# A change to a kernel

A Trainium2 kernel in raw Bass. Each change is traced through the code before it is run; then its result is given, and at the end why.

## The inputs

From the reference program:

~~~python
kernel_name = 'mk_vit_tower_d1_tok_img256_r4_30f2f9'
~~~

The reference program's inputs, by name, type and shape:

~~~text
x: float32 [4, 64, 64, 64]
L0_tok_qkv_w: float32 [192, 64]
L0_tok_qkv_b: float32 [192]
L0_tok_proj_w: float32 [64, 64]
L0_tok_proj_b: float32 [64]
L0_attn_W_dbc: float32 [64, 48]
L0_attn_W_dt: float32 [16, 64]
L0_attn_b_dt: float32 [64]
L0_attn_A_log: float32 [64, 16]
L0_attn_D: float32 [64]
L0_ffn_router_w: float32 [32, 64]
L0_ffn_router_b: float32 [32]
L0_ffn_W1: float32 [32, 64, 16]
L0_ffn_b1: float32 [32, 16]
L0_ffn_W2: float32 [32, 16, 64]
L0_ffn_b2: float32 [32, 64]
~~~

## The kernel

This version passes the check below. Parts that the changes do not touch are left out, as marked.

~~~python
from contextlib import ExitStack
import concourse.bass as bass
from concourse import mybir
F32 = mybir.dt.float32
I32 = mybir.dt.int32
BF16 = mybir.dt.bfloat16
ALU = mybir.AluOpType
ACT = mybir.ActivationFunctionType
AX = mybir.AxisListType
P = 128
C = 64
NH, HD = 8, 8
SIDE = 64
L = SIDE * SIDE
BATCH = 4
HALVES = 2
SLOTS = BATCH * L // P
# ... lines 18 to 20 left out
NS = 16
RANK = 16
NE, HID = 32, 16
# ... lines 24 to 27 left out
TAIL = 64
BLK = 504
BLOCKS = (L - TAIL) // BLK
# ... lines 31 to 42 left out
K_END = K_WIN + 2
def vit_layer(nc, x, qkv_w, qkv_b, proj_w, proj_b, w_dbc, w_dt, b_dt, a_log, d_skip,
              router_w, router_b, w1, b1, w2, b2, consts, out):
    ctx = ExitStack()
    with ctx:
        def sb(name, shape, dt=F32):
            return ctx.enter_context(nc.sbuf_tensor(name, shape, dt))
        def sem(name):
            return ctx.enter_context(nc.semaphore(name))
        psum = ctx.enter_context(nc.psum_tensor("psum", [P, 8, 512], F32))
        banks = [psum[:, i, :] for i in range(8)]
        kc = sb("kc", [P, K_END])
        h_all = sb("h_all", [P, SLOTS, C])
# ... lines 56 to 62 left out
        bias_col = sb("bias_col", [P, 1])
# ... lines 64 to 66 left out
        d_col = sb("d_col", [P, 1])
        a_neg = sb("a_neg", [P, NS])
# ... lines 69 to 74 left out
        moe = dict(w1x=sb("w1x", [P, NE, HID]), w2x=sb("w2x", [P, 4, C]), b1c=sb("b1c", [P, 4]),
                   b2p=sb("b2p", [96, C], BF16), b2r=sb("b2r", [96, C]), rw=sb("rw", [NE, 2, C]),
                   rwx=sb("rwx", [P, 2, NE]), rb_row=sb("rb_row", [P, NE]))
        with ExitStack() as stages:
            work = stages.enter_context(nc.sbuf_tensor("work", [P, 9168], F32))
# ... lines 80 to 141 left out
            with nc.Block() as block:
                @block.sync
                def _(sp):
                    sp.dma_start(kc[:, :], consts).then_inc(kc_in, 16)
# ... lines 146 to 156 left out
                    rw, rb_row, b1c, b2r, w1x, w2x = (moe[n] for n in ("rw", "rb_row", "b1c", "b2r", "w1x", "w2x"))
# ... lines 158 to 160 left out
                    sp.dma_start(rb_row[:, :], router_b.partition_broadcast(P)).then_inc(moe_in, 16)
# ... lines 162 to 166 left out
                    for d in range(2):
                        sp.dma_start(w1x[64 * d:64 * d + 64, :, :], w1.rearrange("e d h -> d e h")).then_inc(moe_in, 16)
                    sp.dma_start(w2x[:, :, :], w2.rearrange("(g e) h d -> (e h) g d", g=4)).then_inc(moe_in, 16)
# ... lines 170 to 177 left out
                def _(act):
# ... lines 179 to 187 left out
                    for n in range(0, 8, 2):
                        copy_x(act, act.activation, n, ACT.Copy).then_inc(x_even, 1)
                    act.wait_ge(bias_ready, 1)
                    for m in range(32):
                        dst, psum_in, bias, scale = copy_qk(act, m, m % 2)
                        act.activation(dst, psum_in, ACT.Identity, bias=bias, scale=scale).then_inc(qk_act, 1)
                        if m in TURN_AT:
                            copy_x(act, act.activation, TURN_AT[m], ACT.Copy).then_inc(x_even, 1)
                        if m == 20:
                            act.wait_ge(scan_in, 16 * 9)
                            act.activation(a_neg[:, :], a_neg[:, :], ACT.Exp).then_inc(a_done, 1)
# ... lines 199 to 202 left out
                def _(pool):
# ... lines 204 to 213 left out
                    for qk in range(2):
                        for eta in range(2):
# ... lines 216 to 222 left out
                            pool.tensor_tensor(dst[0], part(w_qkv_t), trig(K_COSR), ALU.mult).then_inc(rot_made, 1)
                            pool.tensor_tensor(dst[1], part(w_swap), trig(K_SINR), ALU.mult).then_inc(rot_made, 1)
# ... lines 225 to 233 left out
                            pool.sem_inc(rot_ready, 1)
# ... lines 235 to 247 left out
                def _(pe):
# ... lines 249 to 272 left out
                    pe.transpose(banks[2][:, P + C:2 * P], praw[:, :, :], kc[0:C, 0:C]).then_inc(wt_done, 1)
# ... lines 274 to 319 left out
                def _(dve):
# ... lines 321 to 339 left out
                    for qk in range(2):
                        rb_cos = psum[:, 1, 16 * qk + 16:16 * qk + 24]
                        dve.tensor_scalar(rb_cos, kc[:, K_COSC:K_COSC + 8], bqk[:, qk:qk + 1],
                                          SCALE if qk == 0 else 1.0, ALU.mult, ALU.mult).then_inc(prep, 1)
                    for qk in range(2):
                        rb_cos = psum[:, 1, 16 * qk + 16:16 * qk + 24]
                        dve.wait_ge(prep, 4 + qk)
                        dve.scalar_tensor_tensor(rbias[:, qk, :], kc[:, K_SINC:K_SINC + 8], bqk_swap[:, qk:qk + 1], rb_cos,
                                                 ALU.mult, ALU.add).then_inc(prep, 1)
                    dve.wait_ge(prep, 7)
                    dve.sem_inc(bias_ready, 1)
# ... lines 351 to 361 left out
                    for r in range(2):
                        q = slice(64 * r, 64 * r + 64)
                        dve.scalar_tensor_tensor(w_out[q, r, C:P], w_mean[q, :].broadcast_to([C, C]), 1.0 / C,
                                                 banks[2][q, 3 * C:4 * C], ALU.mult, ALU.add).then_inc(w_out_set, 1)
                    dve.wait_ge(bias_done, 1)
                    dve.tensor_copy(bias_col[:, :], banks[3][:, C:C + 1])
                    dve.tensor_reduce(nmean[:, :], banks[3][:, 0:C], AX.X, ALU.add, negate=True).then_inc(mean_done, 1)
                    dve.wait_ge(mean_done, 1)
                    dve.scalar_tensor_tensor(bias_c[:, :], nmean[:, :].broadcast_to([P, C]), 1.0 / C, banks[3][:, 0:C],
                                             ALU.mult, ALU.add).then_inc(mean_done, 1)
                    for m in range(32):
                        dst, psum_in, bias, scale = copy_qk(dve, m, 1 - m % 2)
                        dve.tensor_scalar(dst, psum_in, scale, bias, ALU.mult, ALU.add).then_inc(qk_dve, 1)
# ... lines 375 to 379 left out
                        if m == 24:
# ... lines 381 to 386 left out
                            dve.tensor_scalar(a_neg[:, :], a_neg[:, :], -1.0, None, ALU.mult).then_inc(a_done, 1)
# ... lines 388 to 408 left out
def mask_qk(pool, t, i):
    kc, raw = t["kc"], t["raw"]
# ... lines 411 to 417 left out
def attention(t, sem, take):
    kc, h_all, xT, qkT, u_all, banks, psum = (t[n] for n in ("kc", "h_all", "xT", "qkT", "u_all", "banks", "psum"))
# ... lines 420 to 451 left out
    def live(i, lag):
        return 0 <= i - lag < QUADS
    def first(i, lag=0):
        return i - lag <= 0
    def run_sp(sp, ahead):
        def body(i, par):
            if live(i, -1) and i >= 1:
                sp.wait_ge(k_masked, i)
                sp.wait_ge(q_masked, i)
                fetch_qk(sp, t, i + 1)
            if live(i, 0) and i >= 1:
                sp.wait_ge(v_done, i * 2)
                fetch_x(sp, t, i)
        steps(sp, body, ahead)
    def run_pool(pool, ahead):
        pool.memset(mhalf[:, :], -0.5).then_inc(power_set, 1)
        pool.wait_ge(power_set, 1)
        def body(i, par):
            if live(i, 3):
                pool.wait_ge(var_done, i - 2)
                pool.tensor_tensor(rstd[:, :], var[:, :], mhalf[:, :], ALU.pow).then_inc(rstd_done, 1)
                pool.wait_ge(rstd_done, i - 2)
                if not first(i, 3):
                    pool.wait_ge(u_turned, i - 3)
                pool.tensor_tensor(xh[:, :, :], xc[:, 1 - par, :, :],
                                   rstd[:, :].unsqueeze(2).broadcast_to([P, 4, C]), ALU.mult
                                   ).then_inc(xh_done, 1)
            if live(i, 2):
                pool.wait_ge(xc_done, i - 1)
                pool.tensor_tensor(xc[:, par, :, :], xc[:, par, :, :],
                                   bias_c[:, :].unsqueeze(1).broadcast_to([P, 4, C]), ALU.add).then_inc(xc_biased, 1)
                pool.wait_ge(xc_biased, i - 1)
                if not first(i, 2):
                    pool.wait_ge(ssum_done, i - 2)
                pool.tensor_tensor(sq[:, :, :], xc[:, par, :, :], xc[:, par, :, :], ALU.mult
                                   ).then_inc(sq_done, 1)
            if live(i, -2) and i >= -1:
                pool.wait_ge(qk_staged[par], (i + 2) // 2 * 128 + 128)
                pool.wait_ge(scores_done, i * 4 + 8)
                mask_qk(pool, t, i + 2)
        steps(pool, body, ahead)
    def run_pe(pe, ahead):
# ... lines 494 to 571 left out
        def body(i, par):
            if live(i, -1):
                scores(i + 1)
            if live(i, 4):
                turn_u(i - 4, i)
            if live(i, 0):
                turn(i, 1)
            if live(i, 1):
                turn_o(i - 1)
            if live(i, 0):
                products(i, par, 0)
                products(i, par, 1)
            if live(i, -1):
                values(i + 1)
            if live(i, 1):
                project(i - 1)
            if live(i, -1):
                turn(i + 1, 0)
        steps(pe, body, ahead)
    def run_act(act, ahead, amid):
        def exps(i, f):
            act.wait_ge(low_done, i * 2 + (f + 1))
            act.activation(prob[:, f], prob[:, f], ACT.Exp).then_inc(prob_done, 1)
        def copy_t(i, f):
            for half in range(2):
# ... lines 597 to 599 left out
                act.activation(prob_t[:, f, 4 * half:4 * half + 4, :].rearrange("p j q -> p (j q)"),
                               banks[4 + half][:, :], ACT.Copy).then_inc(prob_t_done, 1)
# ... lines 602 to 610 left out
        def copy_o(i):
# ... lines 612 to 614 left out
            act.activation(o_t[:, :], banks[7][:, 0:2 * P], ACT.Copy).then_inc(o_copied, 1)
        projected = banks[7].rearrange("p (s o d) -> p s o d", s=4, o=2)
        act.wait_ge(ones_set, 2)
        def body(i, par):
            if live(i, 4):
                act.wait_ge(u_turned, i - 3)
                j = i - 4
                at = ORDER[j] // 2 * 512 + ORDER[j] % 2 * 32
                act.activation(raster(u_all, at), banks[6][:, 0:256].rearrange(
                    "p (k r x) -> p k r x", k=2, r=8), ACT.Copy).then_inc(u_copied, 1)
            if live(i, 0):
                copy_t(i, 1)
            if live(i, 1):
                copy_o(i - 1)
            amid(i)
            if live(i, -1):
                exps(i + 1, 0)
                copy_v(i + 1, 1 - par)
                exps(i + 1, 1)
                copy_t(i + 1, 0)
            if live(i, 1):
                act.wait_ge(proj_done, i)
                if not first(i, 2):
                    act.wait_ge(xh_done, i - 2)
                act.activation(xc[:, 1 - par, :, :], projected[:, :, 1, :], ACT.Copy).then_inc(xc_done, 1)
                act.activation(h_all[:, bass.ds(ORDER[i - 1] * 4, 4), :], projected[:, :, 0, :], ACT.Copy
                               ).then_inc(h_done, 1)
        steps(act, body, ahead)
    def run_dve(dve, ahead):
# ... lines 644 to 662 left out
        def body(i, par):
            if live(i, -1):
                lower(i + 1, 0)
                lower(i + 1, 1)
            if live(i, 0):
                normalise(i)
            if live(i, 2):
                dve.wait_ge(sq_done, i - 1)
                dve.tensor_reduce(ssum[:, :], sq[:, :, :], AX.X, ALU.add).then_inc(ssum_done, 1)
                dve.wait_ge(ssum_done, i - 1)
                dve.tensor_scalar(var[:, :], ssum[:, :], 1.0 / C, LN_EPS, ALU.mult, ALU.add
                                  ).then_inc(var_done, 1)
# ... lines 675 to 677 left out
def raster(arr, at):
    a = arr[:, bass.ds(at, 7 * SIDE + 32)]
    return bass.AP(tensor=a.tensor, offset=a.offset, ap=[list(a.ap[0]), [16, 2], [SIDE, 8], [1, 16]],
                   dep_tracking_offset=a.dep_tracking_offset)
def carve(work, start=0):
# ... lines 683 to 694 left out
def both_stages(nc, block, ctx, t, work):
    w1x, w2x, b1c, b2p, b2r, rwx, rb_row, rw = (
        t[n] for n in ("w1x", "w2x", "b1c", "b2p", "b2r", "rwx", "rb_row", "rw"))
    kc, psum, u, y, du, later, w_delta, wd, b_col, d_col, bias_col, a_neg = (
        t[n] for n in ("kc", "psum", "u", "y", "du", "later", "w_delta", "wd", "b_col", "d_col", "bias_col", "a_neg"))
    ident = kc[:, K_IDENT:K_IDENT + P]
    def sb(name, shape, dt=F32):
        return ctx.enter_context(nc.sbuf_tensor(name, shape, dt))
    def sem(name):
        return ctx.enter_context(nc.semaphore(name))
# ... lines 705 to 708 left out
    STEP = 1024
    CH = HALVES * L // STEP
# ... lines 711 to 713 left out
    eps = sb("eps", [P, 1])
    alive = sb("alive", [P, 2 * NS])
    alive_n = sb("alive_n", [1, 2 * NS + 1], I32)
    a_n = sb("a_n", [P, 1])
    RING = 3
# ... lines 719 to 725 stand in the diff
    CHUNK = ((0, 3), (0, 2), (0, 1), (1, 3), (1, 2), (0, 0), (1, 1), (1, 0))
    Z_BANK = (0, 2, 0, 5, 2, 0, 5, 2)
    WIDE_BANK = (7, 5, 6, 7, 5, 6, 7, 5)
    wide = flat[:, 0:2 * NS * P].rearrange("p (n a t) -> p n a t", a=2, t=TAIL)
# ... lines 730 to 733 left out
    u_tail, later_tail, du_tail, y_tail = (
        buf[:, :].rearrange("p (a t) -> p a t", a=2)[:, :, L - TAIL:L] for buf in (u, later, du, y))
    def chunk(k):
        return CHUNK[k][0] * L + CHUNK[k][1] * STEP
# ... lines 738 to 751 left out
    delta_done, suffix_done, du_pool = sem("delta_done"), sem("suffix_done"), sem("du_pool")
    rmin_done, alive_done, count_done, flag_done = sem("rmin_done"), sem("alive_done"), sem("count_done"), sem("flag_done")
    wide_set, tail_bc = sem("wide_set"), sem("tail_bc")
    tail_cum, tail_ln, tail_rec = sem("tail_cum"), sem("tail_ln"), sem("tail_rec")
    tail_du, tail_term, tail_sum, tail_gain = sem("tail_du"), sem("tail_term"), sem("tail_sum"), sem("tail_gain")
    tail_prod, tail_acc, tail_y, y_tail_set = sem("tail_prod"), sem("tail_acc"), sem("tail_y"), sem("y_tail_set")
    y_set, w_zeroed, w_made, rep_staged = sem("y_set"), sem("w_zeroed"), sem("w_made"), sem("rep_staged")
    b_done, c_done, cum_done, lnc_done, rec_done = (
# ... lines 760 to 765 stand in the diff
        eng.wait_ge(flag_done, 2)
        def load(n):
            return eng.value_load(alive_n[0:1, n:n + 1], min_val=0, max_val=P)
        return [(load(n), load(n + NS)) for n in range(SLOW)], load(2 * NS)
    def skip(eng, mine, have, n):
        if not (isinstance(have, int) and have == 0):
            eng.wait_ge(mine[-1], have)
        for s in mine:
            eng.sem_inc(s, n)
    def rest(eng, mine, some, start, full, near, none=lambda states: None):
        with eng.If(some > 0):
            with eng.Fori(SLOW, NS) as n:
# ... lines 778 to 780 left out
                with eng.If(is_far > 0):
                    full(n)
                with eng.Else():
                    with eng.If(is_near > 0):
                        skip(eng, mine, n * BLOCKS, BLOCKS - 1)
# ... lines 786 to 798 left out
    def _(pe):
        def z(k):
            pe.wait_ge(u_copied, QUADS if CHUNK[k][0] else QUADS // 2)
            if k in (2, 4, 5, 6, 7):
                pe.wait_ge(delta_done, {2: 1, 4: 2, 5: 3, 6: 4, 7: 5}[k])
# ... lines 804 to 807 left out
        def spread(p):
            if 3 <= p < 7:
                pe.wait_ge(tail_term, p - 2)
            if p == 7:
                pe.wait_ge(tail_gain, 1)
            pe.matmul(psum[:, WIDE_BANK[p], :], same[:, :], flat[:, p * PIECE:p * PIECE + PIECE],
                      start=True, stop=True).then_inc(tail_bc, 1)
# ... lines 815 to 826 left out
        pe.transpose(psum[:, 7, 0:NE], rw[:, :, :], kc[0:NE, 0:NE]).then_inc(rw_turned, 1)
# ... lines 828 to 838 left out
        pe.wait_ge(delta_done, 7)
        for p in range(1, 3):
            spread(p)
        alive_of, some = flags(pe)
        for p in range(3, 8):
            spread(p)
        def body(q, blk, wb, wc):
            if not (isinstance(q, int) and q == 0):
                pe.wait_ge(term_done, q)
            else:
                pe.wait_ge(delta_done, CH)
                pe.wait_ge(w_made, 8)
            for k, w, done in ((0, wb, b_done), (2, wc, c_done)):
                if k == 2 and not (isinstance(q, int) and q == 0):
                    pe.wait_ge(out_done, q)
                for half in range(HALVES):
                    m = pe.matmul(psum[:, k + half, 0:BLK], w[:, :],
                                  u[:, half * L + blk * BLK:half * L + blk * BLK + BLK], start=True, stop=True)
                m.then_inc(done, 1)
# ... lines 858 to 862 left out
        mine = (b_done, c_done)
# ... lines 864 to 891 left out
    def _(act):
        def below(k):
            act.wait_ge(z_done, k + 1)
            b = Z_BANK[k]
            act.activation(tmp(k), psum[:, b:b + 2, :].rearrange("p b n -> p (b n)"), ACT.Relu,
                           bias=knee_b[:, 0:1], scale=-1.0).then_inc(below_done, 1)
        def grown(k):
            act.wait_ge(below_done, k + 1)
            act.activation(tmp(k), tmp(k), ACT.Exp, scale=-1.0, bias=knee[:, 0:1]).then_inc(e_done, 1)
        def logged(k):
            act.wait_ge(e_done, k + 1)
            act.activation(tmp(k), tmp(k), ACT.Ln, bias=1.0).then_inc(ln_done, 1)
# ... lines 904 to 929 left out
        for m in range(2):
            k = slice(m * 1024, m * 1024 + 1024)
            act.wait_ge(tail_arg, m + 1)
            act.activation(tail_a[:, k], tail_a[:, k], ACT.Exp).then_inc(tail_cum, 1)
            act.wait_ge(tail_cum, m + 1)
            act.activation(tail_b[:, k], tail_a[:, k], ACT.Ln, bias=eps[:, 0:1]).then_inc(tail_ln, 1)
        for k in range(7, CH):
# ... lines 937 to 940 left out
        act.activation(tail_b[:, :], tail_b[:, :], ACT.Exp, scale=-1.0).then_inc(tail_rec, 1)
        def exponent(q, blk, r, scale):
            if isinstance(q, int) and q == 0:
                act.wait_ge(suffix_done, CH)
                act.wait_ge(tail_bc, 2)
            if isinstance(q, int) and q == 1:
                act.wait_ge(tail_bc, 6)
            if not (isinstance(q, int) and q < RING):
                act.wait_ge(ratio_done, q - (RING - 1))
                act.wait_ge(sum_done, q - (RING - 2))
            act.activation(cums[r], block_of(later, blk), ACT.Exp, scale=scale).then_inc(cum_done, 1)
        def logarithm(q, r):
            act.wait_ge(cum_done, q + 1)
            if isinstance(q, int) and q == 0:
# ... lines 955 to 969 stand in the diff
            for k in range(BLOCKS):
                if k < BLOCKS - 1:
                    exponent(q + (k + 1), k + 1, (r + k + 1) % RING, scale)
# ... lines 973 to 1004 stand in the diff
                skip(act, mine, BLOCKS + 1, BLOCKS - 1)
            with act.Else():
                skip(act, mine, BLOCKS, BLOCKS)
# ... lines 1008 to 1014 stand in the diff
    @block.gpsimd
    def _(pool):
        pool.memset(ones[:, :], 1.0).then_inc(const_set, 1)
        pool.memset(eps[:, :], SCAN_EPS).then_inc(const_set, 1)
# ... lines 1019 to 1031 left out
        pool.tensor_copy(b2p[:, :], b2r[:, :]).then_inc(b2_split, 1)
        pool.wait_ge(b2_split, 1)
        done = 1
        for j in range(1, 3):
            for k in range(j, 3):
                q = slice(32 * k, 32 * k + 32)
                pool.tensor_tensor(b2r[q, :], b2r[q, :], b2p[q, :], ALU.subtract).then_inc(b2_split, 1)
                done += 1
                pool.wait_ge(b2_split, done)
                pool.tensor_copy(b2p[q, :], b2r[q, :]).then_inc(b2_split, 1)
# ... lines 1042 to 1048 left out
        pool.memset(later[:, L - 1:L], 0.0).then_inc(last_set, 1)
        pool.memset(later[:, 2 * L - 1:2 * L], 0.0).then_inc(last_set, 1)
# ... lines 1051 to 1055 left out
        def tail_argument(m):
# ... lines 1057 to 1059 left out
            pool.tensor_tensor(tail_a[:, m * 1024:m * 1024 + 1024].rearrange("p (n a t) -> p n a t", a=2, t=TAIL),
                               a_neg[:, m * 8:m * 8 + 8].unsqueeze(2).unsqueeze(3).broadcast_to(wide_t),
                               later_tail.unsqueeze(1).broadcast_to(wide_t), ALU.mult).then_inc(tail_arg, 1)
        def times_u(k):
            pool.wait_ge(suffix_done, k + 1)
            pool.tensor_tensor(du[:, part(k)], du[:, part(k)], u[:, part(k)], ALU.mult).then_inc(du_pool, 1)
        def tail_times(j):
            pool.wait_ge(tail_ln, j // 2 + 1)
            pool.wait_ge(du_pool, 4)
            pool.tensor_tensor(tail_a[:, piece(j)].rearrange("p (n a t) -> p n a t", a=2, t=TAIL),
                               tail_a[:, piece(j)].rearrange("p (n a t) -> p n a t", a=2, t=TAIL),
                               du_tail.unsqueeze(1).broadcast_to([P, 4, 2, TAIL]), ALU.mult).then_inc(tail_du, 1)
# ... lines 1072 to 1082 left out
        mine = (duc_done, y_added)
        alive_of, some = flags(pool)
        times_u(6)
        times_u(7)
        def duc(q, blk, r):
            pool.wait_ge(lnc_done, q + 1)
            pool.wait_ge(du_pool, CH)
# ... lines 1090 to 1099 stand in the diff
            pool.tensor_tensor(tail_a[:, piece(j)], tail_a[:, piece(j)], tail_b[:, piece(j)], ALU.mult
# ... lines 1101 to 1122 stand in the diff
            for k in range(BLOCKS - 1):
                duc(BLOCKS + k + 1, k + 1, (BLOCKS + k + 1) % RING)
                add(BLOCKS + k, k)
            add(2 * BLOCKS - 1, BLOCKS - 1)
        with pool.Else():
            with pool.If(alive_of[1][1] > 0):
                duc(BLOCKS, BLOCKS - 1, BLOCKS % RING)
                kept_back()
                add(BLOCKS, BLOCKS - 1)
                pool.wait_ge(duc_done, BLOCKS + 1)
# ... lines 1133 to 1138 stand in the diff
                pool.wait_ge(s, n * BLOCKS)
            pool.wait_ge(tail_y, n * 2 + 1)
            pool.tensor_copy(a_n[:, :], a_neg[:, bass.ds(n, 1)]).then_inc(rep_staged, 1)
            pool.wait_ge(rep_staged, n * 5 + 1)
# ... lines 1143 to 1148 left out
        def full(n):
            for k in range(BLOCKS):
                duc(n * BLOCKS + k, k, k % RING)
                add(n * BLOCKS + k, k)
        def near(n):
            duc(n * BLOCKS + (BLOCKS - 1), BLOCKS - 1, (BLOCKS - 1) % RING)
            add(n * BLOCKS + (BLOCKS - 1), BLOCKS - 1)
        pool.sem_inc(rep_staged, SLOW * 5)
        rest(pool, mine, some, start, full, near)
    @block.vector
    def _(dve):
        dve.memset(knee[:, :], KNEE).then_inc(knee_set, 1)
        dve.memset(rwx[:, :, :], 0.0).then_inc(rwx_zeroed, 1)
        dve.tensor_scalar(knee_b[:, :], b_col[:, :], -1.0, KNEE, ALU.mult, ALU.add).then_inc(knee_set, 1)
        def delta(k):
# ... lines 1164 to 1167 left out
            dve.scalar_tensor_tensor(du[:, part(k)], psum[:, b:b + 2, :].rearrange("p b n -> p (b n)"), b_col[:, 0:1],
                                     tmp(k), ALU.add, ALU.max).then_inc(delta_done, 1)
        def suffix(k):
            dve.wait_ge(delta_done, k + 1)
# ... lines 1172 to 1174 left out
            first = 0.0
            if CHUNK[k][1] < 3:
                dve.wait_ge(suffix_done, ahead_of(k) + 1)
                first = later[:, chunk(k) + STEP - 1:chunk(k) + STEP]
            dve.tensor_tensor_scan(backwards(later, at - 1, n), unit.to_broadcast([P, n]), backwards(du, at, n),
                                   first, ALU.mult, ALU.add).then_inc(suffix_done, 1)
        def tail_times_b(j):
            dve.wait_ge(tail_bc, j + 1)
# ... lines 1183 to 1191 left out
        def tail_times_c(j):
            dve.wait_ge(tail_bc, j + 5)
            dve.wait_ge(tail_rec, 1)
            dve.tensor_tensor(tail_b[:, piece(j)], tail_b[:, piece(j)], psum[:, WIDE_BANK[j + 4], :], ALU.mult
                              ).then_inc(tail_gain, 1)
# ... lines 1197 to 1208 left out
        dve.memset(segments.rearrange("p (r t) -> p r t", t=TAIL)[:, :, 0], 0.0).then_inc(seg_set, 1)
        for k in range(1, 3):
            delta(k)
            suffix(k)
        dve.tensor_tensor(wide[:, :, 0], u_tail[:, 0].unsqueeze(1).broadcast_to([P, 2 * NS, TAIL]),
# ... lines 1214 to 1220 stand in the diff
            dve.tensor_scalar(low[:, m:m + 1], later[:, last:last + 1], later[:, L + last:L + last + 1], None,
                              ALU.min).then_inc(rmin_done, 1)
        dve.wait_ge(rmin_done, 2)
        dve.tensor_tensor(decay, a_neg[:, :].unsqueeze(1).broadcast_to([P, 2, NS]),
                          low.unsqueeze(2).broadcast_to([P, 2, NS]), ALU.mult).then_inc(rmin_done, 1)
# ... lines 1226 to 1232 left out
        for b in range(2):
            q = slice(64 * b, 64 * b + 64)
            dve.tensor_copy(rwx[q, b, :], psum[q, 7, 0:NE]).then_inc(rw_read, 1)
# ... lines 1236 to 1248 left out
        suffix(7)
        tail_times_b(2)
        tail_times_b(3)
        for j in range(4):
# ... lines 1253 to 1259 stand in the diff
            dve.tensor_tensor(a, a, psum[:, 0:2, 0:BLK], ALU.mult).then_inc(term_done, 1)
            dve.wait_ge(term_done, q + 1)
            for half in range(HALVES):
                first = 0.0 if fresh else cums[(r - 1) % RING][:, half, BLK - 1:BLK]
# ... lines 1264 to 1277 stand in the diff
                body(q + k, (r + k) % RING, k == 0)
        def carry(n, r):
            dve.wait_ge(tail_y, n * 2 + 1)
            for half in range(HALVES):
                g = tail_b[:, n * P + half * TAIL:n * P + half * TAIL + TAIL] if isinstance(n, int) else (
# ... lines 1283 to 1311 stand in the diff
            dve.wait_ge(rep_staged, n * 5 + 5)
        def full(n):
            whole(n * BLOCKS)
            carry(n, (BLOCKS - 1) % RING)
        def near(n):
            body(n * BLOCKS + (BLOCKS - 1), (BLOCKS - 1) % RING, True)
            carry(n, (BLOCKS - 1) % RING)
        rest(dve, mine, some, start, full, near, lambda states: dve.sem_inc(tail_y, 2 * states))
        dve.wait_ge(tail_acc, 1)
        dve.wait_ge(tail_y, 2 * NS + 1)
        dve.tensor_copy(y_tail, carried).then_inc(y_tail_set, 1)
        dve.wait_ge(y_tail_set, 1)
        dve.tensor_tensor(y_tail, y_tail, psum[:, 7, 0:P].rearrange("p (a t) -> p a t", a=2), ALU.add
# ... lines 1325 to 1328 left out
def store_quad(eng, out, src, i, done, parts=(0, 1, 2, 3)):
    at = i // 2 * 512 + i % 2 * 32 + i // 16 * L
    flat = out.rearrange("b t d -> (b t) d")
    for n in parts:
        k, b2 = n // 2, n % 2
        a = flat[bass.ds(at + (k * 16 + b2 * L), 1), :]
        dst = bass.AP(tensor=a.tensor, offset=a.offset, ap=[[SIDE * C, 8], [C, 16], [1, C]],
# ... lines 1336 to 1343 stand in the diff
    def sem(name):
        return ctx.enter_context(nc.semaphore(name))
# ... lines 1346 to 1351 stand in the diff
    sq = sb("m_sq", [P, 4, C])
    ssum = sb("m_ssum", [P, 4])
    var = sb("m_var", [P, 4])
# ... lines 1355 to 1362 left out
    mark = sb("mark", [P, 4, 3, NE], BF16)
    mark_t = sb("mark_t", [96, 2, 2 * P], BF16)
    hid = sb("hid", [P, 4, 4 * P])
# ... lines 1366 to 1371 stand in the diff
    x_turned, x_copied, logits_done, lg_done = sem("m_x_turned"), sem("m_x_copied"), sem("logits_done"), sem("lg_done")
    best_done, eq_done, rank_done, chosen = sem("best_done"), sem("eq_done"), sem("rank_done"), sem("chosen")
    mark_turned, mark_act, mark_dve = sem("mark_turned"), sem("mark_act"), sem("mark_dve")
# ... lines 1375 to 1382 left out
    def steps(eng, body):
        for i in range(-2, LAST + 1):
            body(i)
    def live(i, lag):
        return not isinstance(i, int) or 0 <= i - lag < QUADS
    def first(i, lag=0):
        return isinstance(i, int) and i - lag <= 0
    with nc.Block() as block:
# ... lines 1391 to 1394 left out
                store_quad(sp, out, out_st[:, i % 2], i, stored[i % 2], (0, 1) if i == QUADS - 1 else (0, 1, 2, 3))
            for par in range(2):
                sp.wait_ge(stored[par], QUADS // 2 * 64)
# ... lines 1398 to 1408 stand in the diff
                pool.tensor_tensor(sq[:, :, :], xc[:, :, :], xc[:, :, :], ALU.mult).then_inc(sq_done, 1)
                pool.wait_ge(var_done, i + 1)
                pool.tensor_tensor(rstd[:, :], var[:, :], mhalf[:, :], ALU.pow).then_inc(rstd_done, 1)
                pool.wait_ge(rstd_done, i + 1)
                if not first(i):
                    pool.wait_ge(x_turned, i)
                pool.tensor_tensor(xh[:, :, :], xc[:, :, :], rstd[:, :].unsqueeze(2).broadcast_to([P, 4, C]),
                                   ALU.mult).then_inc(xh_done, 1)
            steps(pool, body)
        @block.tensor
        def _(pe):
# ... lines 1420 to 1424 left out
            def x_part(i, g, b, start):
                q = slice(64 * b, 64 * b + 64)
                for c in range(2):
                    m = pe.matmul(psum[64 * c:64 * c + 64, HID_BANK[g], 256 * b:256 * b + 256],
                                  w1x[q, g * 8 + 4 * c:g * 8 + 4 * c + 4, :],
# ... lines 1430 to 1432 left out
            def body(i):
# ... lines 1434 to 1468 left out
                if live(i, -1):
                    pe.wait_ge(y_staged, i + 2)
# ... lines 1471 to 1476 left out
                    m.then_inc(y_turned, 1)
# ... lines 1478 to 1484 left out
                if live(i, 1):
                    pe.wait_ge(x_copied, i)
                    for k in range(2):
                        m = pe.matmul(psum[:, 1, 256 + k * 2 * NE:256 + k * 2 * NE + 2 * NE], x_t[:, (i - 1) % 2, k, :],
                                      rwx[:, :, :], start=True, stop=True, skip_group_check=True)
                    m.then_inc(logits_done, 1)
                if live(i, 2):
                    for b in range(2):
                        pe.matmul(psum[64 * b:64 * b + 64, 6, 0:256], b2p[:, :], mark_t[:, b, :],
                                  start=True, stop=False, skip_group_check=True)
                    for g in OUT_ORDER:
# ... lines 1496 to 1499 left out
                        for b in range(2):
                            m = pe.matmul(psum[64 * b:64 * b + 64, 6, 0:256], w2x[:, g, :],
# ... lines 1502 to 1505 left out
            steps(pe, body)
        @block.scalar
        def _(act):
            def relu(i, g):
# ... lines 1510 to 1518 stand in the diff
                    act.activation(mark_t[:, 0, :], psum[0:96, 2, 0:256], ACT.Copy).then_inc(mark_act, 1)
                if live(i, 1):
                    act.wait_ge(x_turned, i)
                    act.activation(x_t[:, (i - 1) % 2, :, :].rearrange("p k t -> p (k t)"), psum[:, 1, 0:256], ACT.Copy
                                   ).then_inc(x_copied, 1)
                if live(i, 2):
                    if not first(i, 2):
                        act.wait_ge(o_done, i * 2 - 4)
                    relu(i, 0)
                    relu(i, 1)
# ... lines 1529 to 1536 stand in the diff
                        act.wait_ge(o_turned, i - 2)
                    act.activation(o_t[:, :, :].rearrange("p k t -> p (k t)"), psum[:, 6, 0:256], ACT.Copy
                                   ).then_inc(o_copied, 1)
            steps(act, body)
# ... lines 1541 to 1543 left out
        def _(dve):
            def body(i):
# ... lines 1546 to 1548 left out
                if live(i, 3):
                    dve.wait_ge(o_turned, i - 2)
                    if not first(i, 4):
                        dve.wait_ge(stored[(i - 3) % 2], (i - 3) // 2 * 64)
                    dve.scalar_tensor_tensor(out_st[:, (i - 3) % 2], psum[:, 0, 256:512].rearrange("p (s d) -> p s d", s=4),
                                             0.0, h_all[:, bass.ds(i * 4 - 12, 4), :], ALU.max, ALU.add
# ... lines 1555 to 1561 left out
                if live(i, -1):
                    h = h_all[:, bass.ds(i * 4 + 4, 4), :]
                    dve.wait_ge(y_turned, i + 2)
# ... lines 1565 to 1568 left out
                    dve.tensor_reduce(nsum[:, :], h, AX.X, ALU.add, negate=True).then_inc(nsum_done, 1)
# ... lines 1570 to 1572 left out
                    dve.scalar_tensor_tensor(xc[:, :, :], nsum[:, :].unsqueeze(2).broadcast_to([P, 4, C]),
                                             1.0 / C, h, ALU.mult, ALU.add).then_inc(xc_done, 1)
                if live(i, 1):
                    dve.wait_ge(logits_done, i)
                    dve.tensor_tensor(lg[:, :, :], psum[:, 1, 256:256 + 4 * NE].rearrange("p (s e) -> p s e", s=4),
                                      rb_row[:, :].unsqueeze(1).broadcast_to([P, 4, NE]), ALU.add).then_inc(lg_done, 1)
# ... lines 1579 to 1595 left out
                if live(i, -1):
                    dve.wait_ge(sq_done, i + 2)
                    dve.tensor_reduce(ssum[:, :], sq[:, :, :], AX.X, ALU.add).then_inc(ssum_done, 1)
# ... lines 1599 to 1645 left out
~~~

## The check

Each version is built for the chip and then run in the instruction-level simulator with its race detector on. The run must end, and the outputs must be finite and agree with the reference within bounds. A version can fail by a data race, a semaphore race, a deadlock, NaN or inf, wrong values, a read of memory that it has not written, or a refusal by the build. The simulator fills memory that was never written with NaN and refuses most reads of bytes that still belong to an earlier tile.

## Change 1, to the kernel above

~~~diff
--- before.py
+++ after.py
@@ -719,7 +719,8 @@
     bufs = take([P, RING + 2, 2 * BLK])
     flat = bufs[:, :, :].rearrange("p a n -> p (a n)")
     cums = [bufs[:, r, :].rearrange("p (a t) -> p a t", a=2) for r in (0, 2, 4)]
-    log_cum, ratio = (bufs[:, r, :].rearrange("p (a t) -> p a t", a=2) for r in (1, 3))
+    odd_buf, even_buf = (bufs[:, r, :].rearrange("p (a t) -> p a t", a=2) for r in (1, 3))
+    ratio, log_bank = odd_buf, psum[:, 5:7, 0:BLK]
     carried = psum[:, 4, P:2 * P].rearrange("p (a t) -> p a t", a=2)
     segments = psum[:, 4, 2 * P:4 * P]
     knee, knee_b = sb("knee", [P, 1]), sb("knee_b", [P, 1])
@@ -760,6 +761,10 @@
         sem("b_done"), sem("c_done"), sem("cum_done"), sem("lnc_done"), sem("rec_done"))
     duc_done, term_done, sum_done, ratio_done, out_done, y_added = (
         sem("duc_done"), sem("term_done"), sem("sum_done"), sem("ratio_done"), sem("out_done"), sem("y_added"))
+    def log_of(q):
+        return odd_buf if isinstance(q, int) and q == 0 else log_bank
+    def rec_of(q):
+        return odd_buf if isinstance(q, int) and q < BLOCKS and q % 2 else even_buf
     def block_of(arr, blk):
         return arr[:, :].rearrange("p (a t) -> p a t", a=2)[:, :, blk * BLK:blk * BLK + BLK]
     def flags(eng):
@@ -955,15 +960,18 @@
                 act.wait_ge(tail_bc, 4)
             else:
                 act.wait_ge(rec_done, q)
-            act.activation(log_cum, cums[r], ACT.Ln, bias=eps[:, 0:1]).then_inc(lnc_done, 1)
+                act.wait_ge(tail_gain, 4)
+            act.activation(log_of(q), cums[r], ACT.Ln, bias=eps[:, 0:1]).then_inc(lnc_done, 1)
         def recip(q):
             act.wait_ge(lnc_done, q + 1)
-            if isinstance(q, int) and q == 0:
-                act.wait_ge(tail_gain, 4)
+            if isinstance(q, int) and q < 2:
+                act.wait_ge(tail_bc, 8)
+            elif isinstance(q, int) and q <= BLOCKS:
+                act.wait_ge(ratio_done, q - 1)
             else:
                 act.wait_ge(ratio_done, q)
-            act.activation(psum[:, 5:7, 0:BLK], log_cum, ACT.Exp, scale=-1.0).then_inc(rec_done, 1)
-        def whole(q, scale, after):
+            act.activation(rec_of(q), log_of(q), ACT.Exp, scale=-1.0).then_inc(rec_done, 1)
+        def whole(q, scale):
             r = q if isinstance(q, int) else 0
             exponent(q, 0, r % RING, scale)
             logarithm(q, r % RING)
@@ -973,32 +981,25 @@
                 recip(q + k)
                 if k < BLOCKS - 1:
                     logarithm(q + (k + 1), (r + k + 1) % RING)
-                after(k)
         def last_block(q, r, scale):
             exponent(q, BLOCKS - 1, r, scale)
             logarithm(q, r)
             recip(q)
-        def nothing(k):
-            pass
-        def skipped(k):
-            act.activation(block_of(y, k), block_of(u, k), ACT.Identity, bias=bias_col[:, 0:1], scale=d_col[:, 0:1]).then_inc(y_set, 1)
         mine = (cum_done, lnc_done, rec_done)
         alive_of, some = flags(act)
         with act.If(alive_of[0][0] > 0):
-            whole(0, a_neg[:, 0:1], skipped)
+            whole(0, a_neg[:, 0:1])
         with act.Else():
             act.wait_ge(suffix_done, CH)
             act.wait_ge(tail_bc, 8)
             act.wait_ge(tail_gain, 4)
-            for k in range(BLOCKS):
-                skipped(k)
             with act.If(alive_of[0][1] > 0):
                 skip(act, mine, 0, BLOCKS - 1)
                 last_block(BLOCKS - 1, (BLOCKS - 1) % RING, a_neg[:, 0:1])
             with act.Else():
                 skip(act, mine, 0, BLOCKS)
         with act.If(alive_of[1][0] > 0):
-            whole(BLOCKS, a_neg[:, 1:2], nothing)
+            whole(BLOCKS, a_neg[:, 1:2])
         with act.Else():
             with act.If(alive_of[1][1] > 0):
                 last_block(BLOCKS, BLOCKS % RING, a_neg[:, 1:2])
@@ -1008,7 +1009,7 @@
         def start(n):
             act.wait_ge(rep_staged, n * 5 + 1)
         def full(n):
-            whole(n * BLOCKS, a_n[:, 0:1], nothing)
+            whole(n * BLOCKS, a_n[:, 0:1])
         def near(n):
             last_block(n * BLOCKS + (BLOCKS - 1), (BLOCKS - 1) % RING, a_n[:, 0:1])
         rest(act, mine, some, start, full, near)
@@ -1090,10 +1091,12 @@
             pool.tensor_tensor(cums[r], cums[r], block_of(du, blk), ALU.mult).then_inc(duc_done, 1)
         def add(q, blk):
             pool.wait_ge(out_done, q + 1)
-            pool.wait_ge(y_set, min(q + 1, BLOCKS) if isinstance(q, int) else BLOCKS)
-            if not (isinstance(q, int) and q < BLOCKS):
-                pool.wait_ge(y_added, q)
+            pool.wait_ge(y_added, q)
             pool.tensor_tensor(block_of(y, blk), block_of(y, blk), ratio, ALU.add).then_inc(y_added, 1)
+        def times_rec(blk):
+            pool.wait_ge(sum_done, blk + 1)
+            pool.wait_ge(rec_done, blk + 1)
+            pool.tensor_tensor(block_of(y, blk), cums[blk % RING], rec_of(blk), ALU.mult).then_inc(ratio_done, 1)
         def tail_product(j):
             pool.wait_ge(tail_sum, j + 1)
             pool.wait_ge(tail_gain, j + 1)
@@ -1101,22 +1104,30 @@
                                ).then_inc(tail_prod, 1)
         with pool.If(alive_of[0][0] > 0):
             duc(0, 0, 0)
+            duc(1, 1, 1)
+            tail_product(0)
             for k in range(BLOCKS - 1):
-                duc(k + 1, k + 1, (k + 1) % RING)
-                add(k, k)
-                if 1 <= k < 5:
+                times_rec(k)
+                if k < BLOCKS - 2:
+                    duc(k + 2, k + 2, (k + 2) % RING)
+                if 2 <= k < 5:
                     tail_product(k - 1)
         with pool.Else():
             for j in range(4):
                 tail_product(j)
+            pool.wait_ge(delta_done, CH)
+            pool.memset(y[:, :].rearrange("p (a t) -> p a t", a=2)[:, :, 0:L - TAIL], 0.0).then_inc(y_set, 1)
+            pool.wait_ge(y_set, 1)
             with pool.If(alive_of[0][1] > 0):
-                skip(pool, mine, 0, BLOCKS - 1)
+                pool.sem_inc(duc_done, BLOCKS - 1)
                 duc(BLOCKS - 1, BLOCKS - 1, (BLOCKS - 1) % RING)
             with pool.Else():
-                skip(pool, mine, 0, BLOCKS)
+                pool.sem_inc(duc_done, BLOCKS)
         def kept_back():
             with pool.If(alive_of[0][1] > 0):
-                add(BLOCKS - 1, BLOCKS - 1)
+                times_rec(BLOCKS - 1)
+                pool.wait_ge(ratio_done, BLOCKS)
+            pool.sem_inc(y_added, BLOCKS)
         with pool.If(alive_of[1][0] > 0):
             duc(BLOCKS, 0, BLOCKS % RING)
             kept_back()
@@ -1133,6 +1144,7 @@
                 skip(pool, mine, BLOCKS + 1, BLOCKS - 1)
             with pool.Else():
                 kept_back()
+                pool.wait_ge(out_done, BLOCKS)
                 skip(pool, mine, BLOCKS, BLOCKS)
         def start(n):
             for s in (c_done, rec_done, out_done, y_added):
@@ -1214,7 +1226,7 @@
                           wd[:, RANK:].unsqueeze(2).broadcast_to([P, 2 * NS, TAIL]), ALU.mult).then_inc(wide_set, 1)
         delta(3)
         suffix(3)
-        dve.tensor_scalar(carried, u_tail, d_col[:, 0:1], bias_col[:, 0:1], ALU.mult, ALU.add).then_inc(tail_y, 1)
+        dve.memset(carried, 0.0).then_inc(tail_y, 1)
         low, decay = psum[:, 4, 8:10], psum[:, 4, 16:16 + 2 * NS].rearrange("p (m n) -> p m n", m=2)
         dve.wait_ge(suffix_done, 4)
         for m, last in enumerate((L - TAIL - BLK - 1, L - TAIL - 1)):
@@ -1253,7 +1265,7 @@
             tail_times_c(j)
         for j in range(1, 4):
             tail_run(j)
-        def body(q, r, fresh):
+        def add_up(q, r, fresh):
             a = cums[r]
             dve.wait_ge(b_done, q + 1)
             dve.wait_ge(duc_done, q + 1)
@@ -1264,14 +1276,24 @@
                 m = dve.tensor_tensor_scan(a[:, half, :], unit.to_broadcast([P, BLK]), a[:, half, :],
                                            first, ALU.mult, ALU.add)
             m.then_inc(sum_done, 1)
+        def times_c(blk):
+            dve.wait_ge(ratio_done, blk + 1)
+            dve.wait_ge(c_done, blk + 1)
+            dve.tensor_tensor(block_of(y, blk), block_of(y, blk), psum[:, 2:4, 0:BLK], ALU.mult).then_inc(out_done, 1)
+        def finish(q, r):
             dve.wait_ge(sum_done, q + 1)
             dve.wait_ge(rec_done, q + 1)
-            if not (isinstance(q, int) and q < 1):
+            if isinstance(q, int) and q == BLOCKS:
+                dve.wait_ge(ratio_done, q)
+            else:
                 dve.wait_ge(y_added, q)
-            dve.tensor_tensor(ratio, a, psum[:, 5:7, 0:BLK], ALU.mult).then_inc(ratio_done, 1)
+            dve.tensor_tensor(ratio, cums[r], rec_of(q), ALU.mult).then_inc(ratio_done, 1)
             dve.wait_ge(ratio_done, q + 1)
             dve.wait_ge(c_done, q + 1)
             dve.tensor_tensor(ratio, ratio, psum[:, 2:4, 0:BLK], ALU.mult).then_inc(out_done, 1)
+        def body(q, r, fresh):
+            add_up(q, r, fresh)
+            finish(q, r)
         def whole(q):
             r = q if isinstance(q, int) else 0
             for k in range(BLOCKS):
@@ -1283,29 +1305,42 @@
                     tail_b[:, bass.ds(n * P + half * TAIL, TAIL)])
                 dve.scalar_tensor_tensor(carried[:, half, :], g, cums[r][:, half, BLK - 1:BLK], carried[:, half, :],
                                          ALU.mult, ALU.add).then_inc(tail_y, 1)
+        def kept_back():
+            with dve.If(alive_of[0][1] > 0):
+                times_c(BLOCKS - 1)
         mine = (term_done, sum_done, ratio_done, out_done)
         alive_of, some = flags(dve)
         dve.wait_ge(tail_gain, 4)
         with dve.If(alive_of[0][0] > 0):
-            whole(0)
+            add_up(0, 0, True)
+            for k in range(1, BLOCKS):
+                add_up(k, k % RING, False)
+                times_c(k - 1)
             carry(0, (BLOCKS - 1) % RING)
         with dve.Else():
             with dve.If(alive_of[0][1] > 0):
                 skip(dve, mine, 0, BLOCKS - 1)
-                body(BLOCKS - 1, (BLOCKS - 1) % RING, True)
+                add_up(BLOCKS - 1, (BLOCKS - 1) % RING, True)
                 carry(0, (BLOCKS - 1) % RING)
             with dve.Else():
                 skip(dve, mine, 0, BLOCKS)
                 dve.sem_inc(tail_y, 2)
         with dve.If(alive_of[1][0] > 0):
-            whole(BLOCKS)
+            add_up(BLOCKS, BLOCKS % RING, True)
+            kept_back()
+            finish(BLOCKS, BLOCKS % RING)
+            for k in range(1, BLOCKS):
+                body(BLOCKS + k, (BLOCKS + k) % RING, False)
             carry(1, (2 * BLOCKS - 1) % RING)
         with dve.Else():
             with dve.If(alive_of[1][1] > 0):
-                body(BLOCKS, BLOCKS % RING, True)
+                add_up(BLOCKS, BLOCKS % RING, True)
                 carry(1, BLOCKS % RING)
+                kept_back()
+                finish(BLOCKS, BLOCKS % RING)
                 skip(dve, mine, BLOCKS + 1, BLOCKS - 1)
             with dve.Else():
+                kept_back()
                 skip(dve, mine, BLOCKS, BLOCKS)
                 dve.sem_inc(tail_y, 2)
         def start(n):
@@ -1336,8 +1371,8 @@
                       dep_tracking_offset=a.dep_tracking_offset)
         eng.dma_start(dst, src[:, 2 * k + b2, :]).then_inc(done, 16)
 def experts(nc, ctx, t, out):
-    kc, psum, y, h_all, w1x, w2x, b1c, b2p, rwx, rb_row = (
-        t[n] for n in ("kc", "psum", "y", "h_all", "w1x", "w2x", "b1c", "b2p", "rwx", "rb_row"))
+    kc, psum, u, y, d_col, bias_col, h_all, w1x, w2x, b1c, b2p, rwx, rb_row = (
+        t[n] for n in ("kc", "psum", "u", "y", "d_col", "bias_col", "h_all", "w1x", "w2x", "b1c", "b2p", "rwx", "rb_row"))
     ident = kc[:, K_IDENT:K_IDENT + P]
     def sb(name, shape, dt=F32):
         return ctx.enter_context(nc.sbuf_tensor(name, shape, dt))
@@ -1346,6 +1381,7 @@
     off = sb("off", [P, NE, HID], BF16)
     ident_b = sb("ident_b", [P, P], BF16)
     y_st = sb("y_st", [P, 2, P])
+    skip_st = sb("skip_st", [P, 2, P])
     h_seen = sb("h_seen", [P, 1])
     nsum = sb("m_nsum", [P, 4])
     xc = sb("m_xc", [P, 4, C])
@@ -1366,6 +1402,7 @@
     o_t = sb("m_o_t", [P, 2, P])
     out_st = sb("out_st", [P, 2, 4, C])
     power_set, masks_set = sem("m_power_set"), sem("masks_set")
+    skip_made = sem("skip_made")
     y_staged, y_turned, h_done = sem("y_staged"), sem("y_turned"), sem("m_h_done")
     nsum_done, xc_done, sq_done, ssum_done = sem("m_nsum_done"), sem("m_xc_done"), sem("m_sq_done"), sem("m_ssum_done")
     var_done, rstd_done, xh_done = sem("m_var_done"), sem("m_rstd_done"), sem("m_xh_done")
@@ -1398,11 +1435,21 @@
         @block.gpsimd
         def _(pool):
             pool.memset(mhalf[:, :], -0.5).then_inc(power_set, 1)
+            def stage_y(i):
+                pool.wait_ge(skip_made, i + 1)
+                if not first(i):
+                    pool.wait_ge(y_turned, i)
+                pool.tensor_tensor(y_st[:, :, :].rearrange("p k (r x) -> p k r x", r=8),
+                                   skip_st[:, :, :].rearrange("p k (r x) -> p k r x", r=8),
+                                   raster(y, i // 2 * 512 + i % 2 * 32), ALU.add).then_inc(y_staged, 1)
+            stage_y(0)
             pool.tensor_copy(ident_b[:, :], ident).then_inc(masks_set, 1)
             pool.tensor_scalar(off[:, :, :], kc[:, K_EYE:K_EYE + NE].unsqueeze(2).to_broadcast([P, NE, HID]),
                                1.0, BIG, ALU.subtract, ALU.mult).then_inc(masks_set, 1)
             pool.wait_ge(power_set, 1)
             def body(i):
+                if live(i, -1) and i >= 0:
+                    stage_y(i + 1)
                 if not live(i, 0):
                     return
                 pool.wait_ge(xc_done, i + 1)
@@ -1510,9 +1557,10 @@
                 act.wait_ge(hid_done, i * 4 + (g - 7))
                 act.activation(hid[:, g, :], psum[:, HID_BANK[g], :], ACT.Relu, bias=b1c[:, g:g + 1]
                                ).then_inc(relu_act, 1)
-            def stage_y(i):
-                act.activation(y_st[:, :, :].rearrange("p k (r x) -> p k r x", r=8),
-                               raster(y, i // 2 * 512 + i % 2 * 32), ACT.Copy).then_inc(y_staged, 1)
+            def stage_skip(i):
+                act.activation(skip_st[:, :, :].rearrange("p k (r x) -> p k r x", r=8),
+                               raster(u, i // 2 * 512 + i % 2 * 32), ACT.Identity, bias=bias_col[:, 0:1],
+                               scale=d_col[:, 0:1]).then_inc(skip_made, 1)
             def body(i):
                 if live(i, 2):
                     act.wait_ge(mark_turned, i * 2 - 3)
@@ -1529,8 +1577,8 @@
                     relu(i, 3)
                 if live(i, -2):
                     if i >= -1:
-                        act.wait_ge(y_turned, i + 2)
-                    stage_y(i + 2)
+                        act.wait_ge(y_staged, i + 2)
+                    stage_skip(i + 2)
                 if live(i, 2):
                     act.wait_ge(o_done, i * 2 - 2)
                     if not first(i, 2):
~~~

### Trace

1. Hunks, in order.
 - Ring: `log_cum, ratio` become `odd_buf` (slot 1) and `even_buf` (slot 3); `ratio` is slot 1 and `log_bank` is PSUM banks 5-6.
 - New `log_of`, `rec_of`.
 - ACT: new targets and waits in `logarithm` and `recip`; the `skipped` writes of y and their `y_set` increments go.
 - Pool: `add` loses its `y_set` wait; `times_rec`, a memset of y and a new body for `kept_back` arrive.
 - DVE: `carried` is zeroed; `body` splits into `add_up` and `finish`; `times_c` and `kept_back` arrive.
 - Experts: new `skip_st` and `skip_made`; ACT makes d*u+bias, and Pool adds y into `y_st`.

2. Shapes. BLOCKS = (4096-64)/504 = 8 and one slot is 1008 floats. `wide` covers flat 0:4096. With eight pieces of 512, slot 0 needs pieces 0-1, slot 1 (1008:2016) pieces 1-3, slot 2 pieces 3-5, slot 3 (3024:4032) pieces 5-7, slot 4 piece 7. Is each slot free before its first write? log(0) to slot 1 waits `tail_bc` 4. recip(0) to slot 3 waits `tail_bc` 8. exponent(2), slot 4, is issued on ACT after recip(0), so it is behind the same wait. Exponents 0 and 1 wait 2 and 6. All match.

3. Does `log_bank` collide with the spread banks 5 and 6? The first log there is q=1, or 7 or 8 on skipped paths, and each waits `tail_gain` 4, the last `tail_times_c` read. The later printed scan accesses of banks 5-6 are by ACT alone. The PSUM rule in the Trainium skill, two engines in one bank and quadrant, is not hit. The output is fp32, which that page allows ACT to write.

4. ACT buffer reuse. log(q) waits `rec_done` q, so recip(q-1) has read the log. recip(1) writes slot 1, which held log(0): it waits `lnc_done` 2, and log(1) waited `rec_done` 1, so recip(0) has read it. recip(2) writes slot 3 after `ratio_done` 1, meaning times_rec(0) has read it; recip(7) waits 6, recip(8) waits 7 (slot 3 last held q=6). recip(9) waits 9, which is `finish(8)`. In the dynamic loop `isinstance` is false, so slot 3 and the wait `ratio_done` q apply.

5. State 0 with everything alive, by hand. Pool runs duc(0), duc(1), tail_product(0), times_rec(0), duc(2), times_rec(1), duc(3), and so on. DVE runs add_up(0), add_up(1), times_c(0), add_up(2), times_c(1). PE runs b(0), c(0), b(1) (`term_done` 1), then c(1) on `out_done` 1.
 Is there a cycle? add_up(1) needs b(1), issued before c(1), and duc(1). duc(1) needs log(1), which needs recip(0) (`tail_bc` 8) and `tail_gain` 4. In the old order tail_product(0) already followed add(0), which needed DVE's scan body and so `tail_gain` 4; its earlier place right behind duc(1) adds no dependence. Then out_done 1 releases c(1) and b(2), and add_up(2) takes duc(2). exponent(3) needs `ratio_done` 1 and `sum_done` 2; both come before it is needed.
 The last trip is k=6 on Pool: times_rec(6). Duc reached 7 at k=5; tail products 1-3 fell at k=2,3,4. No cycle.

6. Crossing to state 1. Pool runs duc(8), then times_rec(7), then `wait_ge(ratio_done, BLOCKS)`, then `y_added` += 8. DVE runs add_up(7), times_c(6), carry(0), add_up(8), times_c(7), finish(8). duc(8) needs exponent(8): `ratio_done` 6, `sum_done` 7, both available. b(8) needs c(7), which needs `out_done` 7 = times_c(6). finish(8) writes slot 1, last read by times_rec(7): `ratio_done` 8 covers it. add(8) waits `out_done` 9, which counts times_c(7) too. `y_added` 8 precedes times_c(7), but its users wait `out_done` as well. finish(9) waits `y_added` 9, the real add(8). The ring slot of q=7, read by carry(0), is next written by exponent(10), behind `sum_done` 9, which follows carry(0) in the DVE's FIFO.

7. Dead paths. State 0 far dead, near alive: DVE skips 7 on its four semaphores, ACT skips 7, Pool increments `duc_done` 7. recip(7) needs `ratio_done` 6, met. times_rec(7) needs `sum_done` 8, which follows DVE's skip, so the two `ratio_done` incrementers are ordered. Blocks 0-6 of y are zero from Pool's memset, ordered by `y_set`; block 7 follows it.
 Both dead: skip of 8 everywhere, y is zero.
 State 1 dead: both engines run `kept_back`; Pool waits `out_done` 8, which times_c(7) or the skip gives, then `y_added` 8 lets `skip` pass. DVE's skip waits `out_done` 8.
 State 1 near: add_up(8), carry, times_c(7), finish(8), then add(8, 7) behind `out_done` 9. Counts end at 16 in every case.

8. Does y hold scratch when times_rec first writes it? exponent(0) waits `suffix_done` 8, and each suffix waits its delta; the dead path waits `delta_done` CH before its memset. Scratch read by `delta` is finished either way. The definition of `tmp` is left out; both paths are ordered regardless.

9. Operand legality. times_rec is on Pool with y, ring and rec slots, all SBUF; `log_bank` never reaches Pool. times_c has one PSUM input, within the VectorE limit. `finish` now reads two SBUF tensors, both over all 128 partitions, so they start in one quadrant. stage_y has three free dimensions, the same rank as `tail_argument` on this engine.

10. Arithmetic. Block terms are cums*rec*C as before, only reassociated. The d*u+bias term left both y blocks and `carried`, and `stage_skip` adds it over the full raster, tail included, once. The y raster and u raster use the same offset.

11. Experts pipeline. ACT at i=-2 makes skip 0; Pool's first stage_y(0) takes `skip_made` 1. ACT at i=-1 waits `y_staged` 1 before overwriting `skip_st`. Pool at i=0 runs stage_y(1) on `skip_made` 2 and `y_turned` 1; PE at i=-1 gave that turn. In a middle trip i=10, PE needs `y_staged` 12 from the head of Pool's body(10); that needs `y_turned` 11 (PE trip 9) and body(9), whose xc and var come from DVE trip 8. Last: Pool at i=30 makes 31, and at 31 `live(i,-1)` is false. No cycle, and ACT's new wait needs earlier PE work than the old one.

12. Do u, `d_col` and `bias_col` still live there? The columns are allocated in the outer context. Where u is allocated, and whether the `t` given to `experts` carries it, is left out; nothing printed shows it freed. `skip_st` adds 1 KiB.

13. Weighing. No printed line gives a fault. The riskiest new access is times_rec and times_c sharing y and the rec slots between Pool, DVE and ACT, closed by `act.wait_ge(ratio_done, q - 1)` and by `out_done` in `add`. The remaining doubt is the unseen allocation of u. The forecast is a pass.

Verdict before the run: it passes the check (chance of passing: 80 in 100).

### Result

The version failed with a data race.

~~~text
RaceCondition: Single-core race (core 0)
READ(work) without proper synchronization with prior op WRITE(work) which is DVE instruction #407, but this READ is only synchronized with DVE instructions through #406.
Prior Instruction I-7935 : DVE TensorScalarPtr wait:S[term_done]>=8 out=[dt.float32@work_set+2016:[[9168, 128], [1, 504]]] in=[dt.float32@psum_set+2048:[[4096, 128], [0, 504]], dt.float32@work_set+503:[[9168, 128], [1, 1]], dt.float32@work_set+2016:[[9168, 128], [1, 504]]] op0=AluOpType.mult reverse0=False op1=AluOpType.add reverse1=False apply_transpose=False is_tensor_scalar_addr=False is_scalar_tensor_tensor=True is_tensor_tensor_scan=True negate_second_output=False 
Current Instruction I-7941 : DVE TensorScalarPtr wait:S[tail_y]>=1 out=[dt.float32@psum_set+2176:[[4096, 128], [1, 64]]] in=[dt.float32@work_set+7088:[[9168, 128], [1, 64]], dt.float32@work_set+2519:[[9168, 128], [1, 1]], dt.float32@psum_set+2176:[[4096, 128], [1, 64]]] op0=AluOpType.mult reverse0=False op1=AluOpType.add reverse1=False apply_transpose=False is_tensor_scalar_addr=False is_scalar_tensor_tensor=True is_tensor_tensor_scan=False negate_second_output=False  update:S[tail_y]++1
Prior Instruction Traceback:
  File
~~~

## Trying a fix

The message pairs a DVE scan writing `work_set+2016` after `term_done` 8 with the scalar `work_set+2519` of a DVE instruction writing `psum_set+2176`. Slot 2 starts at 2 * 1008 = 2016 and 2016 + 503 = 2519, so these are the half 0 scan of add_up(7) in `cums[1]` and the first half of `carry(0, ...)`. The current instruction's `tail_y` 1 comes from the early memset. DVE program order alone does not guarantee that a write is finished before a later read. Formerly `body` waited `sum_done` q + 1 before any carry; the change moved that wait into `finish`, which state 0 never calls. The state 0 near path and the state 1 near path, where `carry` precedes `finish`, have the same slip. Each needs its scan's count before `carry`: 8, 8 and 9. The counts differ by path, so the waits belong at the calls. The traceback is cut after "File".

~~~diff
--- before.py
+++ after.py
@@ -1317,4 +1317,5 @@
                 add_up(k, k % RING, False)
                 times_c(k - 1)
+            dve.wait_ge(sum_done, BLOCKS)
             carry(0, (BLOCKS - 1) % RING)
         with dve.Else():
@@ -1322,4 +1323,5 @@
                 skip(dve, mine, 0, BLOCKS - 1)
                 add_up(BLOCKS - 1, (BLOCKS - 1) % RING, True)
+                dve.wait_ge(sum_done, BLOCKS)
                 carry(0, (BLOCKS - 1) % RING)
             with dve.Else():
@@ -1336,4 +1338,5 @@
             with dve.If(alive_of[1][1] > 0):
                 add_up(BLOCKS, BLOCKS % RING, True)
+                dve.wait_ge(sum_done, BLOCKS + 1)
                 carry(1, BLOCKS % RING)
                 kept_back()
~~~

Each wait names the count raised by the scan just issued, so both halves have landed before `carry` reads them. The near path reaches 8 as 7 skipped plus 1. No wait depends on later work, so no deadlock is added. The scan in the next `add_up` is already behind a later `term_done`. What remains is a fault hidden in `experts` or in left-out lines, such as where `u` lives; a pass is likely. Chance of passing: 84 in 100.

The patched version passed the check.

The pass confirms that DVE lacked a completion wait between the `add_up(7)` scan and `carry(0, ...)`; the patched version was not run on a chip. No run tested the two near-path waits alone. The patch cures the fault and keeps the whole change. `carry` itself, given a count per path, would be another place.

## Why change 1 failed

The deciding rule is in the Trainium skill's VectorE page: the drain after a DVE instruction does not make a same-engine read-after-write safe, and a stale scalar operand was measured. In the passing kernel, `dve.wait_ge(sum_done, q + 1)` stood in `body` after the scan and protected `carry`.

That page also says one intervening DVE op removed the staleness. Here half 1's scan and `times_c(6)` intervene, so harm on a chip is unclear (not run).

The trace in hindsight. Step 6 listed "add_up(7), times_c(6), carry(0)" and asked only whether a later `exponent(10)` could overwrite the ring slot. It never asked whether carry's read follows the scan's completion. Step 7 passed the same gap twice: state 0 near, where carry directly follows `add_up(BLOCKS - 1, ...)`, and state 1 near, "add_up(8), carry, times_c(7), finish(8)". DVE program order was taken as enough.

In the diff, `dve.wait_ge(sum_done, q + 1)` stays as context but stands under the new `def finish(q, r):`. Listing the waits inside `times_c` (`ratio_done`, `c_done`) and inside `carry` (`tail_y`) would have shown that none names `sum_done` 8.

Step 13 is false where it says "No printed line gives a fault": the missing wait shows in the printed diff. It also ranked the wrong access as riskiest. The slot arithmetic of step 2 and the semaphore counts of steps 4 to 7 hold on recount.

To carry over. When a DVE helper is split or reordered, list for each later DVE read of its result the completion wait or explicit drain that still stands between them, because the engine's program order and the drain after a DVE instruction do not replace it.
